# A change to a kernel

A Trainium2 kernel in Tile for eight cores. Each change is traced through the code before it is run; then its result is given, and at the end why.

## The inputs

From the reference program:

~~~python
kernel_name = 'mk_prb_d1_jaxref_r4_5e4d83'
~~~

The reference program's inputs, by name, type and shape, before any split over the cores:

~~~text
L0_attn_x: bfloat16 [2, 1024, 512]
L0_attn_Wq: bfloat16 [512, 512]
L0_attn_Wk: bfloat16 [512, 512]
L0_attn_Wv: bfloat16 [512, 512]
L0_attn_Wg: bfloat16 [512, 512]
L0_attn_Wo: bfloat16 [512, 512]
L0_attn_gamma: bfloat16 [512]
L0_attn_beta: bfloat16 [512]
L0_ffn_up_kernel: bfloat16 [512, 2048]
L0_ffn_up_bias: bfloat16 [2048]
L0_ffn_down_kernel: bfloat16 [2048, 512]
L0_ffn_down_bias: bfloat16 [512]
~~~

## The kernel

This version passes the check below. Parts that the changes do not touch are left out, as marked.

~~~python
from contextlib import ExitStack
import concourse.bass as bass
import concourse.tile as tile
from concourse import mybir
from concourse.libnrt import PhysicalAddress, get_dma_mask_from_physical, logical_to_physical_core_id
BF = mybir.dt.bfloat16
F32 = mybir.dt.float32
I16 = mybir.dt.int16
A = mybir.AluOpType
ACT = mybir.ActivationFunctionType
X = mybir.AxisListType.X
D = 512
# ... lines 13 to 24 left out
def kernel(tc: tile.TileContext, ins: dict, outs: list) -> None:
    nc = tc.nc
    x = ins["L0_attn_x"]
    out = outs[0]
    V, S, P, T = nc.vector, nc.scalar, nc.gpsimd, nc.tensor
    with (
        tc.sbuf_pool(name="sb", bufs=1) as sb,
        tc.psum_pool(name="pm", bufs=2) as pm,
        tc.psum_pool(name="pt", bufs=2) as pt,
# ... lines 34 to 47 stand in the diff
            up_n = mk([128, 4, 256], BF, "up_n")
            dn_n = mk([128, 2, 512], BF, "dn_n")
            wn = {nm: mk([128, 512], BF, "wn_" + nm) for nm in ("g", "v", "k", "q")}
            def load_w(nm):
                nc.scalar.dma_start(out=wn[nm][:], in_=ins["L0_attn_W" + nm][:, :])
# ... lines 53 to 65 left out
            nc.sync.dma_start(out=up_n[:], in_=ins["L0_ffn_up_kernel"].rearrange("(k p) f -> p k f", p=128))
            nc.sync.dma_start(out=dn_n[:], in_=ins["L0_ffn_down_kernel"].rearrange("(k p) f -> p k f", p=128))
            xo = mk([128, 2, 512], BF, "xo")
# ... lines 69 to 82 stand in the diff
                            pattern=[[-1, 128]], channel_multiplier=1)
            L = mk([128, 4, 32], BF, "Lmat")
            Lc = mk([128, 4, 32], BF, "Lc")
            P.memset(L[:], 1.0)
            P.affine_select(out=L[:], in_=L[:], compare_op=A.is_ge, fill=0.0, base=0,
                            pattern=[[32, 4], [1, 32]], channel_multiplier=-1)
            P.affine_select(out=L[:], in_=L[:], compare_op=A.is_ge, fill=0.0, base=-16,
                            pattern=[[-32, 4], [0, 32]], channel_multiplier=1)
            P.affine_select(out=L[:], in_=L[:], compare_op=A.is_ge, fill=0.0, base=31,
                            pattern=[[32, 4], [0, 32]], channel_multiplier=-1)
            P.memset(Lc[:], -1.0)
# ... lines 94 to 101 left out
            P.memset(H[:], 1.0)
            P.affine_select(out=H[:], in_=H[:], compare_op=A.is_ge, fill=0.0, base=0,
                            pattern=[[-16, 8]], channel_multiplier=1)
            P.affine_select(out=H[:], in_=H[:], compare_op=A.is_ge, fill=0.0, base=15,
                            pattern=[[16, 8]], channel_multiplier=-1)
            cm = mk([128, 4, 32], I16, "cmask")
            P.memset(cm[:], 1)
            cmask = mk([128, 8, 32], I16, "cmask8")
            for g in range(4):
                P.affine_select(out=cm[32 * g:32 * g + 32, 0, :], in_=cm[32 * g:32 * g + 32, 0, :],
                                compare_op=A.is_ge, fill=0, base=0, pattern=[[1, 32]], channel_multiplier=-1)
# ... lines 113 to 118 stand in the diff
            P.memset(nhalf[:], -0.5)
            dfull = [mk([128, 32, 17], F32, f"dfull{i}") for i in range(2)]
            M = [mk([128, 32, 17], F32, f"M{i}") for i in range(2)]
            Ts = [mk([128, 32, 17], BF, f"T{i}") for i in range(2)]
# ... lines 123 to 125 left out
            def quant(pq, wt, G, tag, E):
                am = mk([128, G, 4], F32, tag + "am")
                g = G // len(pq)
                for k, part in enumerate(pq):
# ... lines 130 to 144 left out
                xs = mk([128, G, 32, 4], BF, tag + "xs")
                E["xs"].tensor_tensor(out=xs[:], in0=wt, in1=over_rows(inv), op=A.mult)
# ... lines 147 to 165 left out
                qf = mk([128, G, 128], BF, tag + "qf")
                E["qf"].tensor_tensor(out=qf[:].rearrange("p g (j b) -> p g j b", j=32), in0=xs[:],
                                in1=over_rows(sc), op=A.mult)
                yield qf
            def steps(g, n):
                for _ in range(n):
                    r = next(g)
                return r
            def evac(eng, out, in_):
                return S.copy(out=out, in_=in_) if eng is S else eng.tensor_copy(out, in_)
# ... lines 176 to 188 left out
            q1 = mk([128, 1024], BF, "q1")
            k1 = mk([128, 1024], BF, "k1")
# ... lines 191 to 200 stand in the diff
                S.activation(out=mean[nm][:], in_=sm[:], func=ACT.Copy, scale=-1.0 / D)
            def shift(E, out, in_, col):
                if E is V:
                    V.tensor_scalar(out=out, in0=in_, scalar1=col, scalar2=None, op0=A.add)
                elif E is S:
                    S.activation(out=out, in_=in_, func=ACT.Identity, bias=col)
                else:
                    P.tensor_tensor(out=out, in0=in_, in1=col.to_broadcast([128, 512]), op=A.add)
            def w_centre(nm, E):
                shift(E, wc[nm][:], wn[nm][:], mean[nm][:])
            def w_transpose(nm):
                p_w = pw.tile([128, 4, 128], BF, name="p_w", tag="w")
                for kt in range(4):
                    T.transpose(p_w[:, kt, :], wc[nm][:, 128 * kt:128 * kt + 128], ident[:])
                psum["w" + nm] = p_w
            def w_evac(nm):
                S.activation(out=wT[:, :, wT_at[nm], :], in_=psum["w" + nm][:], func=ACT.Copy,
                             scale=-1.0 if nm == "g" else 1.0)
# ... lines 219 to 224 left out
            def x_evac(n0, eng):
                evac(eng, xT[:, :, 128 * n0:128 * n0 + 256].rearrange("p k (i t) -> p k i t", i=2), psum["x", n0][:])
            def gram(n0):
                p_gm = pw.tile([128, 2, 129], F32, name="p_gm", tag="w")
                for i in range(2):
                    for kt in range(4):
                        xs = xT[:, kt, 128 * (n0 + i):128 * (n0 + i) + 128]
                        T.matmul(p_gm[:, i, 0:128], lhsT=xs, rhs=xs, start=kt == 0, stop=kt == 3)
                    for kt in range(4):
                        xs = xT[:, kt, 128 * (n0 + i):128 * (n0 + i) + 128]
                        T.matmul(p_gm[:, i, 128:129], lhsT=xs, rhs=onesm[:, 0:1], start=kt == 0, stop=kt == 3)
                psum["gm", n0] = p_gm
            def sums(n0):
                p_gm = pw.tile([128, 2, 129], F32, name="p_gm", tag="w")
                for i in range(2):
                    for kt in range(4):
                        xs = xT[:, kt, 128 * (n0 + i):128 * (n0 + i) + 128]
                        T.matmul(p_gm[:, i, 128:129], lhsT=xs, rhs=onesm[:, 0:1], start=kt == 0, stop=kt == 3)
                psum["gm", n0] = p_gm
            def sums_read(n0):
# ... lines 245 to 251 stand in the diff
                    n = n0 + i
                    dj = mk([128, 128], F32, f"dj{n}")
                    V.scalar_tensor_tensor(out=dj[:], in0=psum["gm", n0][:, i, 0:128], scalar=1.0 / D, in1=ident[:],
                                           op0=A.mult, op1=A.mult, accum_out=ss[:, n:n + 1])
# ... lines 256 to 259 left out
            def rstd_a(hf):
                n4 = slice(4 * hf, 4 * hf + 4)
                V.scalar_tensor_tensor(out=m2[:, n4], in0=sx[:, n4], scalar=1.0 / (D * D), in1=sx[:, n4], op0=A.mult, op1=A.mult)
                V.scalar_tensor_tensor(out=ss[:, n4], in0=ss[:, n4], scalar=EPS, in1=m2[:, n4], op0=A.add, op1=A.subtract)
            def rstd_b(hf):
                n4 = slice(4 * hf, 4 * hf + 4)
                S.activation(out=lv[hf][:], in_=ss[:, n4], func=ACT.Ln)
                S.activation(out=rs[:, n4], in_=lv[hf][:], func=ACT.Exp, scale=-0.5)
            def rstd_c(hf):
                n4 = slice(4 * hf, 4 * hf + 4)
                V.scalar_tensor_tensor(out=rs2[:, n4], in0=rs[:, n4], scalar=32.0 ** -0.5, in1=rs[:, n4], op0=A.mult, op1=A.mult)
            def vg(n0):
# ... lines 272 to 278 left out
            def ez_read(n0):
                for n in (n0, n0 + 1):
                    S.activation(out=ez[:, n, :], in_=psum["vg", n0][:, n - n0, 128:256], func=ACT.Exp, scale=rs[:, n:n + 1])
            def vt_read(n0, E=V):
# ... lines 283 to 286 left out
                    V.tensor_scalar(out=vt[:, n, :], in0=psum["vg", n0][:, n - n0, 0:128], scalar1=rs2[:, n:n + 1],
                                    scalar2=None, op0=A.mult)
            def gate_clamp(hf):
                _, n4 = halves(hf)
                V.tensor_scalar(out=ez[:, n4, :], in0=ez[:, n4, :], scalar1=1e18, scalar2=None, op0=A.min)
            def gate(hf):
                _, n4 = halves(hf)
                S.activation(out=gt[:, n4, :], in_=ez[:, n4, :], func=ACT.Ln, bias=1.0)
            def decay(hf):
# ... lines 296 to 304 left out
            def en_read(hf):
                S.activation(out=en[:, halves(hf)[0]], in_=psum["b", hf][:], func=ACT.Exp, scale=1.0)
            def ep_read(hf):
                S.activation(out=ep[:, halves(hf)[0]], in_=psum["b", hf][:], func=ACT.Exp, scale=-1.0)
            def half_sums(hf):
                V.tensor_copy(hs[:, 32 * hf:32 * hf + 32], psum["h", hf][:].rearrange("p a b -> p (a b)"))
            ds = [mk([128, 16], F32, f"ds{hf}") for hf in range(2)]
            dd = [mk([128, 16], F32, f"dd{hf}") for hf in range(2)]
            def decay_sum(hf):
# ... lines 314 to 320 left out
            def decay_exp(hf):
                S.activation(out=dd[hf][:], in_=ds[hf][:], func=ACT.Exp, scale=-1.0)
            def decay_full(hf):
                P.tensor_copy(dfull[hf][:, :, 0:16], dd[hf][:].unsqueeze(1).to_broadcast([128, 32, 16]))
            def qk(nm, hf):
# ... lines 326 to 331 left out
            def qk_read(nm, hf):
                sl, _ = halves(hf)
                dst, e = (k1, en) if nm == "k" else (q1, ep)
                V.scalar_tensor_tensor(out=dst[:, sl], in0=e[:, sl], scalar=1e30, in1=psum[nm, hf][:],
                                       op0=A.min, op1=A.mult)
            def k_transpose(hf):
                p_kt = pt.tile([128, 4, 128], BF, name="p_kt", tag="tr")
                for i in range(4):
                    n = 4 * hf + i
                    T.transpose(p_kt[:, i, :], k1[:, 128 * n:128 * n + 128], ident[:])
                psum["kt", hf] = p_kt
            def k_evac(hf, E=S):
                evac(E, kt_[:, halves(hf)[1], :], psum["kt", hf][:])
            mvo = mk([128, 2, 2], F32, "mvo")
# ... lines 346 to 358 stand in the diff
                P.tensor_tensor(out=rso[:], in0=veo[:], in1=nhalf[:], op=A.pow)
            xn = [mk([128, 4, 32, 4], BF, f"xn{t}") for t in range(2)]
            def own_norm(t):
                V.tensor_scalar(out=xn[t][:], in0=xo[:, t, :].rearrange("p (k b j) -> p k j b", j=32, b=4),
                                scalar1=mvo[:, 0, t:t + 1], scalar2=rso[:, t:t + 1], op0=A.subtract, op1=A.mult)
            def own_transpose(t):
                p_x = pt.tile([128, 4, 128], BF, name="p_xn", tag="tr")
                for i in range(4):
                    T.transpose(p_x[:, i, :], xn[t][:, i].rearrange("p a b -> p (a b)"), ident[:])
                psum["xn", t] = p_x
            def own_evac(t, eng):
                evac(eng, xnT[:, :, 128 * t:128 * t + 128], psum["xn", t][:])
            ub = mk([128, 16], F32, "ub")
            ubp = mk([8, 2, 32, 4], BF, "ubp")
# ... lines 373 to 444 stand in the diff
            wt_dn = mk([128, 8, 32, 4], BF, "wt_dn")
            dn_src, qd = [], []
            def dn_transpose():
                p_dn = pq.tile([128, 8, 128], BF, name="p_dn", tag="q")
                dn_src.append(p_dn[:].rearrange("p g (b j) -> p g b j", j=32))
                for dq in range(4):
# ... lines 451 to 457 stand in the diff
                           in_=dn_src[0][:, 4 * ch:4 * ch + 4])
            def dn_back(ch):
                pb = pt.tile([128, 2, 256], BF, name="pb_dn", tag="tr")
                for fh in range(2):
                    for dq in range(2):
                        T.transpose(pb[:, fh, 128 * dq:128 * dq + 128], d_qf[ch][:, 2 * dq + fh, :], ident[:])
                psum["pd", ch] = pb
            def dn_pack(ch, E=S):
                evac(E, dnq[ch][:], psum["pd", ch][:].rearrange("p a b -> p (a b)"))
            def dn_send(ch):
                inc = cc.remote_dma_broadcast_einops(wdn[:, ch], dnq[ch][:], remote_sem=cc.sems[1 + ch],
                                                     repeat="R p c -> S p R c")
                cc.wait_inc(cc.sems[1 + ch], inc, acquire=[wdn[:, ch]])
            res = mk([128, 2, 512], BF, "res")
# ... lines 472 to 502 stand in the diff
                        yield c, c // 4, c % 4, slice(32 * (c % 4), 32 * (c % 4) + 32), slice(32 * h, 32 * h + 32), h
            def after(ins, done):
                tc.add_manual_dep(ins.ins, done.ins.name, mybir.DependencyInfo(
                    mybir.DependencyClass.Sync, mybir.DependencyReason.DATA),
                    reason="row tiles of one bank in turn")
            def scores(hf, done=()):
                done = list(done)
                for c, n, s, sp, hp, h in chunks(hf):
                    cs = slice(32 * c, 32 * c + 32)
                    m = T.matmul(GL[sp, h, 0, n, :], lhsT=k1[hp, cs], rhs=q1[hp, cs], start=True, stop=True)
# ... lines 513 to 518 left out
            def states_read(hf, E=S):
# ... lines 520 to 548 left out
            def inter(hf, marked):
                for c, n, s, sp, hp, h in chunks(hf):
                    if c == 0:
                        continue
                    st = Ts[0][hp, :, c - 1] if hf == 0 else Ts[1][hp, :, c - 16]
                    m = T.matmul(GL[hp, s, 0, n, :], lhsT=st, rhs=q1[hp, 32 * c:32 * c + 32], start=False,
# ... lines 555 to 558 left out
            def y_read(i, E):
                evac(E, y[i][:].rearrange("p n s t -> p s n t"), GL[:, 2 * i:2 * i + 2, 0, :])
            def y_send():
                inc_y = 0
# ... lines 563 to 570 stand in the diff
            ms = mk([128, 2, 2], F32, "ms")
            var = mk([128, 2], F32, "var")
            ry = mk([128, 2], F32, "ry")
            att = mk([128, 2, 512], F32, "att")
            def y_square(E=V):
                if E is S:
                    S.activation(out=ysq[:], in_=yr[:], func=ACT.Square)
                else:
                    E.tensor_tensor(out=ysq[:], in0=yr[:], in1=yr[:], op=A.mult)
            def y_sums():
                p_s = pt.tile([128, 2, 2], F32, name="p_s", tag="tr")
                for t in range(2):
                    for k, src in enumerate((yr, ysq)):
                        for j in range(4):
                            T.matmul(p_s[:, k, t:t + 1], lhsT=src[:, 4 * t + j, :], rhs=onesm[:, 0:1], start=j == 0, stop=j == 3)
                psum["ps"] = p_s
            e2 = mk([128, 2], F32, "e2")
            def y_eps():
                P.tensor_scalar(out=e2[:], in0=veo[:], scalar1=EPS, scalar2=None, op0=A.mult)
            def y_var():
                p_s = psum["ps"]
                V.tensor_copy(ms[:], p_s[:])
                V.scalar_tensor_tensor(out=var[:], in0=ms[:, 0, :], scalar=-1.0 / (D * D), in1=ms[:, 0, :], op0=A.mult, op1=A.mult)
                V.scalar_tensor_tensor(out=var[:], in0=ms[:, 1, :], scalar=1.0 / D, in1=var[:], op0=A.mult, op1=A.add)
# ... lines 595 to 606 stand in the diff
                return c0 % 256, slice(c0, c0 + (128 if z else 256))
            def down(ch, t, z=""):
                if ("d", t) not in psum:
                    psum["d", t] = po.tile([128, 512], F32, name=f"p_d{t}")
                o, cs = part(ch, z)
                for r in range(8):
                    for fh in range(2):
                        w0 = 256 * fh + o
                        T.matmul(psum["d", t][:, cs], lhsT=hT[:, 2 * r + fh, 128 * t:128 * t + 128],
                                 rhs=wdn[:, ch, r, w0:w0 + cs.stop - cs.start], start=r == 0 and fh == 0,
                                 stop=r == 7 and fh == 1)
            def result(ch, t, z=""):
                _, cs = part(ch, z)
                V.tensor_tensor(out=res[:, t, cs], in0=psum["d", t][:, cs], in1=att[:, t, cs], op=A.add)
# ... lines 621 to 623 left out
            ):
                def psum_pools(*names):
                    return [stack.enter_context(tc.psum_pool(name=nm, bufs=n)) for nm, n in names]
                pw, pq = psum_pools(("pw", 2), ("pq", 2))
                p_dummy = pm.tile([128, 512], F32, name="p_dummy", tag="mm")
# ... lines 629 to 874 stand in the diff
~~~

## The check

Each version is built for the chip and then run in the instruction-level simulator with its race detector on. The run must end, and the outputs must be finite and agree with the reference within bounds. A version can fail by a data race, a semaphore race, a deadlock, NaN or inf, wrong values, a read of memory that it has not written, or a refusal by the build. The simulator fills memory that was never written with NaN and refuses most reads of bytes that still belong to an earlier tile. Tile gives a tile its slot at its first write; tiles of one tag take their slots in the order in which the code first writes them, while other ready work may be reordered; a deadlock over slots is found when the kernel is built.

## Change 1, to the kernel above

~~~diff
--- before.py
+++ after.py
@@ -34,14 +34,14 @@
     ):
         def mk(shape, dt, name):
             return sb.tile(shape, dt, name=name)
-        wup = mk([128, 8, 1024], BF, "wup")
+        wup = mk([128, 2, 8, 512], BF, "wup")
         wdn = mk([128, 2, 8, 512], BF, "wdn")
         yr = mk([128, 8, 128], BF, "yr")
         gath = mk([128, 8, 2, 512], BF, "gath")
         with tc.collective(
             replica_groups=[list(range(8))],
             shared_outs=[wup[:], wdn[:], yr[:], gath[:]],
-            sems=9,
+            sems=10,
         ) as cc:
             pid = nc.sync.partition_id()
             bidx = nc.sync.snap(pid // 4)
@@ -69,14 +69,14 @@
             nc.sync.dma_start(
                 out=xo[:], in_=x[:, bass.ds(pid * 128, 128), :].rearrange("b p d -> p b d"))
             ubr = mk([8, 256], BF, "ubr")
-            dbb = mk([128, 512], BF, "dbb")
-            gbc = mk([128, 512], BF, "gbc")
-            bbc = mk([128, 512], BF, "bbc")
+            gbr = mk([8, 128], BF, "gbr")
+            dbr = mk([1, 512], BF, "dbr")
             nc.sync.dma_start(out=ubr[:], in_=ins["L0_ffn_up_bias"].rearrange("(r f) -> r f", r=8))
+            nc.sync.dma_start(out=gbr[0:4, :], in_=ins["L0_attn_gamma"].rearrange("(r f) -> r f", r=4))
+            nc.sync.dma_start(out=gbr[4:8, :], in_=ins["L0_attn_beta"].rearrange("(r f) -> r f", r=4))
+            nc.sync.dma_start(out=dbr[:], in_=ins["L0_ffn_down_bias"].rearrange("(o f) -> o f", o=1))
             wo_n = mk([128, 4, 512], BF, "wo_n")
             nc.sync.dma_start(out=wo_n[:], in_=ins["L0_attn_Wo"].rearrange("(k p) f -> p k f", p=128))
-            for row, nm in ((gbc, "L0_attn_gamma"), (bbc, "L0_attn_beta"), (dbb, "L0_ffn_down_bias")):
-                nc.sync.dma_start(out=row[:], in_=ins[nm][:].partition_broadcast(128))
             ident = mk([128, 128], BF, "ident")
             P.memset(ident[:], 0.0)
             P.affine_select(out=ident[:], in_=ident[:], compare_op=A.not_equal, fill=1.0, base=0,
@@ -113,6 +113,9 @@
             V.tensor_copy(cmask[:], cm[:, 0:1, :].to_broadcast([128, 8, 32]))
             onesm = mk([128, 128], BF, "onesm")
             P.memset(onesm[:], 1.0)
+            sel = mk([1, 2], BF, "sel")
+            P.memset(sel[:, 0:1], 0.0)
+            P.memset(sel[:, 1:2], 1.0)
             Asb = mk([128, 4, 8, 32], BF, "Asb")
             V.memset(Asb[:], 0.0)
             nhalf = mk([128, 2], F32, "nhalf")
@@ -191,10 +194,10 @@
             kt_ = mk([128, 8, 128], BF, "k1t")
             hs = mk([128, 64], F32, "hs")
             mean = {}
+            junk = mk([128, 512], BF, "junk")
             psum = {}
             wc = {nm: mk([128, 512], BF, "wc_" + nm) for nm in "gvkq"}
             def w_mean(nm):
-                junk = mk([128, 512], BF, "junk" + nm)
                 sm = mk([128, 1], F32, "wsum" + nm)
                 S.activation(out=junk[:], in_=wn[nm][:], func=ACT.Copy, accum_out=sm[:])
                 mean[nm] = mk([128, 1], F32, "wnm" + nm)
@@ -245,7 +248,6 @@
                 V.tensor_copy(sx[:, n0:n0 + 2], psum["gm", n0][:, :, 128])
             def x_square(n0):
                 for n in (n0, n0 + 1):
-                    junk = mk([128, 512], BF, f"junkx{n}")
                     S.activation(out=junk[:], in_=xb[:, n, :], func=ACT.Square, scale=D ** -0.5, accum_out=ss[:, n:n + 1])
             def gram_read(n0):
                 for i in range(2):
@@ -346,13 +348,19 @@
             rso = mk([128, 2], F32, "rso")
             veo = mk([128, 2], F32, "veo")
             xnT = mk([128, 4, 256], BF, "xnT")
-            so = mk([128, 2, 2], F32, "so")
             def own_sum(i):
                 t, k = i // 2, i % 2
-                junk = mk([128, 512], BF, f"junko{i}")
-                S.activation(out=junk[:], in_=xo[:, t, :], func=(ACT.Copy, ACT.Square)[k], accum_out=so[:, k, t:t + 1])
+                S.activation(out=junk[:], in_=xo[:, t, :], func=(ACT.Copy, ACT.Square)[k], scale=(1.0 / D, D ** -0.5)[k],
+                             accum_out=mvo[:, k, t:t + 1])
+            def own_bn(t):
+                st = mk([128, 6], F32, f"bst{t}")
+                mv = mk([128, 2], F32, f"bmv{t}")
+                V.bn_stats(out=st[:], in_=xo[:, t, :])
+                V.bn_aggr(out=mv[:], in_=st[:])
+                V.tensor_copy(mvo[:, 0, t:t + 1], mv[:, 0:1])
+                V.scalar_tensor_tensor(out=mvo[:, 1, t:t + 1], in0=mv[:, 0:1], scalar=mv[:, 0:1], in1=mv[:, 1:2],
+                                       op0=A.mult, op1=A.add)
             def own_stats():
-                P.tensor_scalar(out=mvo[:], in0=so[:], scalar1=1.0 / D, scalar2=None, op0=A.mult)
                 P.tensor_tensor(out=veo[:], in0=mvo[:, 0, :], in1=mvo[:, 0, :], op=A.mult)
                 P.tensor_tensor(out=veo[:], in0=mvo[:, 1, :], in1=veo[:], op=A.subtract)
                 P.tensor_scalar(out=veo[:], in0=veo[:], scalar1=EPS, scalar2=None, op0=A.add)
@@ -373,72 +381,52 @@
             def ub_pack(E=P):
                 E.tensor_copy(ubp[:], ubr[:].rearrange("p (h b j) -> p h j b", j=32, b=4))
             def vectors():
-                p_g = pt.tile([128, 16], BF, name="p_g", tag="tr")
+                p_g = pt.tile([128, 24], BF, name="p_g", tag="tr")
                 for fh in range(2):
                     T.transpose(p_g[:, 8 * fh:8 * fh + 8], ubp[:, fh].rearrange("p a b -> p (a b)"), ident[0:8, 0:8])
+                T.transpose(p_g[:, 16:24], gbr[:], ident[0:8, 0:8])
                 psum["vec"] = p_g
             def vectors_read():
                 p_g = psum["vec"]
                 V.tensor_copy(ub[:], p_g[:, 0:16])
-            wog = mk([128, 4, 512], BF, "wog")
+                V.tensor_copy(gf[:], p_g[:, 16:20])
+                V.tensor_copy(gb[:].rearrange("p c t -> p t c"), p_g[:, 16:24].rearrange("p (t c) -> p t c", t=2))
+            gf = mk([128, 4], F32, "gf")
+            gb = mk([128, 4, 2], BF, "gb")
+            woT = mk([128, 4, 512], BF, "woT")
             wgT = mk([128, 4, 512], BF, "wgT")
-            gs = mk([128, 4], F32, "gs")
-            bs = mk([128, 4], F32, "bs")
-            gneg = mk([128, 4], F32, "gneg")
-            bcol = mk([128, 4], BF, "bcol")
-            wob = [mk([128, 512], BF, f"wob{o}") for o in range(4)]
-            def times(o, mode, out, row, acc):
-                if mode == 0:
-                    V.scalar_tensor_tensor(out=out, in0=wo_n[:, o, :], scalar=1.0, in1=row[:], op0=A.mult, op1=A.mult,
-                                           accum_out=acc[:, o:o + 1])
+            cb = mk([2, 512], BF, "cb")
+            def wo_transpose(ct):
+                p_w = pt.tile([128, 4, 128], BF, name="p_wo", tag="tr")
+                for o in range(4):
+                    T.transpose(p_w[:, o, :], wo_n[:, o, 128 * ct:128 * ct + 128], ident[:])
+                psum["wo", ct] = p_w
+            def wo_evac(ct, eng):
+                evac(eng, woT[:, ct, :], psum["wo", ct][:].rearrange("p a b -> p (a b)"))
+            def wo_gamma(ct, E):
+                if E is S:
+                    S.activation(out=wgT[:, ct, :], in_=woT[:, ct, :], func=ACT.Copy, scale=gf[:, ct:ct + 1])
                 else:
-                    P.tensor_tensor(out=out, in0=wo_n[:, o, :], in1=row[:], op=A.mult)
-            def wo_gamma(o, mode):
-                times(o, mode, wog[:, o, :], gbc, gs)
-            def wo_beta(o, mode):
-                times(o, mode, wob[o][:], bbc, bs)
-            def row_sum(in_, acc, name):
-                junk = mk([128, 512], BF, name)
-                S.activation(out=junk[:], in_=in_, func=ACT.Copy, accum_out=acc)
-            def wo_gamma_sum(o):
-                row_sum(wog[:, o, :], gs[:, o:o + 1], f"junkgs{o}")
-            def wo_beta_sum(o):
-                row_sum(wob[o][:], bs[:, o:o + 1], f"junkbs{o}")
-            def wo_means():
-                P.tensor_scalar(out=gneg[:], in0=gs[:], scalar1=-1.0 / D, scalar2=None, op0=A.mult)
-            def wo_centre(o, E):
-                shift(E, wog[:, o, :], wog[:, o, :], gneg[:, o:o + 1])
-            def wo_transpose(o):
-                p_w = pt.tile([128, 4, 128], BF, name="p_wo", tag="tr")
+                    V.tensor_scalar(out=wgT[:, ct, :], in0=woT[:, ct, :], scalar1=gf[:, ct:ct + 1], scalar2=None, op0=A.mult)
+            def const_rows():
+                psum["cb"] = pt.tile([2, 512], F32, name="p_cb", tag="tr")
                 for ct in range(4):
-                    T.transpose(p_w[:, ct, :], wog[:, o, 128 * ct:128 * ct + 128], ident[:])
-                psum["wo", o] = p_w
-            def wo_evac(o, eng):
-                evac(eng, wgT[:, :, 128 * o:128 * o + 128], psum["wo", o][:])
-            bias_sb = mk([128, 512], F32, "bias_sb")
-            xob = mk([128, 2, 512], F32, "xob")
-            def bias_col():
-                P.tensor_copy(bcol[:], bs[:])
-            def bias():
-                psum["bi"] = pt.tile([128, 4, 128], F32, name="p_bi", tag="tr")
-                for o in range(4):
-                    T.matmul(psum["bi"][:, o, :], lhsT=bcol[:, o:o + 1].to_broadcast([128, 128]), rhs=ident[:],
-                             start=True, stop=True)
-            def bias_read():
-                V.tensor_tensor(out=bias_sb[:], in0=psum["bi"][:].rearrange("p o c -> p (o c)"), in1=dbb[:], op=A.add)
-            def xo_bias(t, E=P):
-                E.tensor_tensor(out=xob[:, t, :], in0=xo[:, t, :], in1=bias_sb[:], op=A.add)
+                    T.matmul(psum["cb"][:], lhsT=gb[:, ct, :], rhs=woT[:, ct, :], start=ct == 0, stop=False)
+                T.matmul(psum["cb"][:], lhsT=sel[:], rhs=dbr[:], start=False, stop=True)
+            def const_rows_read(E):
+                evac(E, cb[:], psum["cb"][:])
             hT = mk([128, 16, 256], BF, "hT")
-            def up(r):
+            def up(fh, g):
                 p_u = pm.tile([128, 2, 256], F32, name="p_u", tag="mm")
-                for fh in range(2):
+                for k in range(2):
                     for i in range(4):
-                        o = i * 256 + fh * 128
-                        T.matmul(p_u[:, fh, :], lhsT=wup[:, r, o:o + 128], rhs=xnT[:, i, :], start=i == 0, stop=i == 3)
-                psum["u", r] = p_u
-            def gelu(r):
-                for fh in range(2):
-                    S.activation(out=hT[:, 2 * r + fh, :], in_=psum["u", r][:, fh, :], func=ACT.Gelu_apprx_tanh,
+                        T.matmul(p_u[:, k, :], lhsT=wup[:, fh, 2 * g + k, 128 * i:128 * i + 128], rhs=xnT[:, i, :],
+                                 start=i == 0, stop=i == 3)
+                psum["u", fh, g] = p_u
+            def gelu(fh, g):
+                for k in range(2):
+                    r = 2 * g + k
+                    S.activation(out=hT[:, 2 * r + fh, :], in_=psum["u", fh, g][:, k, :], func=ACT.Gelu_apprx_tanh,
                                  bias=ub[:, 8 * fh + r:8 * fh + r + 1])
             dnq = [mk([128, 512], BF, f"dnq{ch}") for ch in range(2)]
             d_qf = [None, None]
@@ -451,7 +439,7 @@
                     for fh in range(2):
                         T.transpose(p_dn[:, 2 * dq + fh, :], dn_n[:, fh, 128 * dq:128 * dq + 128], ident[:])
                 for ch in range(2):
-                    qd.append(quant([dn_src[0][:, 4 * ch:4 * ch + 4]], wt_dn[:, 4 * ch:4 * ch + 4], 4, f"d{ch}", ({"xs": P, "as": P, "qf": V}, {"xs": V, "as": P, "qf": V})[ch]))
+                    qd.append(quant([dn_src[0][:, 4 * ch:4 * ch + 4]], wt_dn[:, 4 * ch:4 * ch + 4], 4, f"d{ch}", ({"xs": V, "as": P, "qf": P}, {"xs": P, "as": V, "qf": V})[ch]))
             def dn_copy():
                 for ch in range(2):
                     S.copy(out=wt_dn[:, 4 * ch:4 * ch + 4].rearrange("p g j b -> p g b j"),
@@ -472,31 +460,30 @@
             warm = mk([128, 512], BF, "warm")
             wt_up = mk([128, 8, 32, 4], BF, "wt_up")
             up_src = []
+            qu, u_qf = [None, None], [None, None]
             def up_transpose(nh):
                 p_up = pq.tile([128, 4, 128], BF, name="p_up", tag="q")
                 for kt in range(4):
                     T.transpose(p_up[:, kt, :], up_n[:, kt, 128 * nh:128 * nh + 128], ident[:])
                 up_src.append(p_up[:].rearrange("p g (b j) -> p g b j", j=32))
+                qu[nh] = quant([up_src[-1]], wt_up[:, 4 * nh:4 * nh + 4], 4, f"u{nh}", ({"xs": P, "as": P, "qf": P}, {"xs": P, "as": V, "qf": P})[nh])
+                src[nh] = up_src[-1]
+            src = [None, None]
             def up_copy(nh):
-                S.copy(out=wt_up[:, 4 * nh:4 * nh + 4].rearrange("p g j b -> p g b j"), in_=up_src[nh])
-            upq = mk([128, 4, 2, 32, 4], BF, "upq")
-            pb_up = []
-            def up_back(u_qf):
-                for i in range(2):
-                    pb = (pq, pt)[i].tile([128, 2, 256], BF, name="pb_up", tag=("q", "tr")[i])
-                    for k in range(2):
-                        for nh in range(2):
-                            T.transpose(pb[:, k, 128 * nh:128 * nh + 128], u_qf[:, 4 * nh + 2 * i + k, :], ident[:])
-                    pb_up.append(pb)
-            def up_pack(i, eng):
-                for k in range(2):
-                    evac(eng, upq[:, 2 * i + k].rearrange("p h j b -> p h b j"),
-                         pb_up[i][:, k].rearrange("p (h b j) -> p h b j", j=32, h=2))
-            def up_send():
+                S.copy(out=wt_up[:, 4 * nh:4 * nh + 4].rearrange("p g j b -> p g b j"), in_=src[nh])
+            upq = mk([128, 2, 4, 32, 4], BF, "upq")
+            pb_up = [None, None]
+            def up_back(nh):
+                pb_up[nh] = pt.tile([128, 4, 128], BF, name="pb_up", tag="tr")
+                for kt in range(4):
+                    T.transpose(pb_up[nh][:, kt, :], u_qf[nh][:, kt, :], ident[:])
+            def up_pack(nh, eng):
+                evac(eng, upq[:, nh].rearrange("p k j b -> p k b j"), pb_up[nh][:].rearrange("p k (b j) -> p k b j", j=32))
+            def up_send(nh):
                 inc_u = cc.remote_dma_broadcast_einops(
-                    wup[:], upq[:].rearrange("p i h j b -> p (i h j b)"), remote_sem=cc.sems[0],
+                    wup[:, nh], upq[:, nh].rearrange("p i j b -> p (i j b)"), remote_sem=cc.sems[3 + nh],
                     repeat="R p c -> S p R c")
-                cc.wait_inc(cc.sems[0], inc_u, acquire=[wup[:]])
+                cc.wait_inc(cc.sems[3 + nh], inc_u, acquire=[wup[:, nh]])
             def chunks(hf):
                 for c in range(16 * hf, 16 * hf + 16):
                     for h in range(4):
@@ -563,8 +550,8 @@
                 for i in range(2):
                     inc_y += cc.remote_dma_broadcast_einops(
                         yr[:, :, 64 * i:64 * i + 64], y[i][:].rearrange("p n s t -> p (n s t)"),
-                        remote_sem=cc.sems[3], rearrange="R p (S t) -> S p R t")
-                cc.wait_inc(cc.sems[3], inc_y, acquire=[yr[:]])
+                        remote_sem=cc.sems[0], rearrange="R p (S t) -> S p R t")
+                cc.wait_inc(cc.sems[0], inc_y, acquire=[yr[:]])
             def gelu_table():
                 S.preload_act_table_set("gelu_apprx_tanh_and_others")
             ysq = mk([128, 8, 128], BF, "ysq")
@@ -595,12 +582,26 @@
                 V.tensor_tensor(out=var[:], in0=var[:], in1=e2[:], op=A.add)
             def y_rstd():
                 P.tensor_tensor(out=ry[:], in0=var[:], in1=nhalf[:], op=A.pow)
+            ycol = mk([128, 2, 2], BF, "ycol")
+            yrow = mk([2, 2, 128], BF, "yrow")
+            def y_cols():
+                P.tensor_scalar(out=ycol[:, :, 0], in0=ms[:, 0, :], scalar1=-1.0 / D, scalar2=None, op0=A.mult)
+                P.tensor_tensor(out=ycol[:, :, 1], in0=var[:], in1=ry[:], op=A.mult)
+            def y_rows():
+                p_r = pt.tile([2, 2, 128], BF, name="p_r", tag="tr")
+                for t in range(2):
+                    T.transpose(p_r[:, t, :], ycol[:, t, :], ident[:])
+                psum["rt"] = p_r
+            def y_rows_read():
+                V.tensor_copy(yrow[:], psum["rt"][:])
             def attn(t):
                 psum["o", t] = po.tile([128, 512], F32, name=f"p_o{t}")
                 for j in range(4):
-                    T.matmul(psum["o", t][:], lhsT=yr[:, 4 * t + j, :], rhs=wgT[:, j, :], start=j == 0, stop=j == 3)
+                    T.matmul(psum["o", t][:], lhsT=yr[:, 4 * t + j, :], rhs=wgT[:, j, :], start=j == 0, stop=False)
+            def attn_fin(t):
+                T.matmul(psum["o", t][:], lhsT=yrow[:, t, :], rhs=cb[:], start=False, stop=True)
             def attn_read(t):
-                V.scalar_tensor_tensor(out=att[:, t, :], in0=psum["o", t][:], scalar=ry[:, t:t + 1], in1=xob[:, t, :],
+                V.scalar_tensor_tensor(out=att[:, t, :], in0=psum["o", t][:], scalar=ry[:, t:t + 1], in1=xo[:, t, :],
                                        op0=A.mult, op1=A.add)
             def part(ch, z):
                 c0 = 256 * ch + (128 if z == "b" else 0)
@@ -629,246 +630,241 @@
                 V.memset(warm[:], 0.0)
                 for _ in range(5):
                     T.matmul(p_dummy[:], lhsT=warm[:, 0:128], rhs=warm[:], start=True, stop=True)
-                qu = quant(up_src, wt_up[:], 8, "u", {"xs": P, "as": V, "qf": V})
                 w_mean("g")
                 w_mean("v")
+                w_centre("g", V)
+                w_transpose("g")
                 w_mean("k")
-                w_centre("v", V)
                 x_transpose(0)
-                w_centre("g", P)
+                w_evac("g")
+                w_centre("v", P)
                 w_mean("q")
-                w_transpose("v")
                 x_evac(0, V)
                 x_transpose(2)
-                w_evac("v")
+                w_centre("q", S)
                 gram(0)
-                w_centre("q", P)
+                w_centre("k", P)
                 x_evac(2, V)
-                w_transpose("g")
+                x_square(4)
+                w_transpose("v")
                 gram_read(0)
                 x_transpose(4)
-                w_evac("g")
-                w_centre("k", P)
                 x_transpose(6)
-                x_evac(4, V)
                 gram(2)
-                x_evac(6, S)
+                x_evac(4, S)
+                x_evac(6, V)
+                up_transpose(0)
+                gram_read(2)
+                up_transpose(1)
+                w_evac("v")
+                steps(qu[0], 1)
+                up_copy(1)
+                vg(0)
+                rstd_a(0)
+                up_copy(0)
+                steps(qu[1], 1)
+                own_sum(3)
+                ub_pack()
+                own_sum(0)
+                sums(4)
+                own_bn(1)
                 vg(2)
-                gram_read(2)
-                rstd_a(0)
+                own_sum(1)
+                sums_read(4)
+                rstd_b(0)
+                steps(qu[0], 3)
+                own_stats()
                 gram(6)
-                rstd_b(0)
+                ez_read(0)
+                steps(qu[1], 3)
+                rstd_c(0)
                 ez_read(2)
-                gram(4)
-                rstd_c(0)
-                ub_pack()
+                vt_read(0)
+                w_transpose("k")
+                wo_transpose(3)
+                vt_read(2, S)
                 gram_read(6)
-                own_sum(1)
-                up_transpose(0)
-                up_transpose(1)
-                vt_read(2)
-                own_sum(0)
-                gram_read(4)
-                vg(0)
-                own_sum(2)
-                steps(qu, 1)
-                up_copy(1)
+                wo_transpose(1)
+                vg(4)
+                y_eps()
+                w_evac("k")
+                gate_clamp(0)
+                steps(qu[1], 1)
+                own_norm(0)
+                wo_evac(3, S)
+                own_norm(1)
+                qk("k", 0)
+                gate(0)
+                steps(qu[0], 1)
+                rstd_a(1)
+                wo_evac(1, S)
+                steps(qu[1], 3)
+                rstd_b(1)
+                decay(0)
+                ez_read(4)
+                steps(qu[1], 2)
+                own_transpose(0)
                 vg(6)
-                rstd_a(1)
-                vt_read(0)
-                up_copy(0)
-                rstd_b(1)
-                steps(qu, 1)
+                ep_read(0)
+                rstd_c(1)
+                steps(qu[1], 2)
+                vt_read(4, S)
+                half_sums(0)
+                steps(qu[0], 3)
+                u_qf[1] = steps(qu[1], 1)
+                wo_transpose(2)
+                en_read(0)
                 dn_transpose()
-                wo_beta(2, 1)
+                own_evac(0, V)
+                wo_evac(2, S)
+                w_transpose("q")
+                qk_read("k", 0)
                 ez_read(6)
-                rstd_c(1)
-                steps(qu, 3)
-                w_transpose("k")
-                ez_read(0)
-                vectors()
-                w_transpose("q")
+                own_transpose(1)
+                steps(qu[0], 2)
+                up_back(1)
                 steps(qd[0], 1)
-                steps(qu, 1)
-                w_evac("k")
-                vg(4)
-                vectors_read()
                 w_evac("q")
+                qk("k", 1)
+                up_pack(1, S)
+                own_evac(1, V)
+                gate_clamp(1)
+                dn_copy()
+                k_transpose(0)
+                steps(qd[0], 3)
+                wo_transpose(0)
+                decay_sum(0)
+                qk("q", 0)
+                k_evac(0, V)
+                up_send(1)
+                decay_exp(0)
+                wo_evac(0, V)
+                gate(1)
+                decay_full(0)
+                steps(qu[0], 2)
+                vt_read(6, S)
                 steps(qd[1], 1)
-                wo_beta_sum(2)
-                vt_read(6)
-                qk("k", 0)
-                ez_read(4)
+                decay(1)
+                u_qf[0] = steps(qu[0], 1)
+                qk("q", 1)
+                qk_read("q", 0)
+                en_read(1)
+                ep_read(1)
                 steps(qd[1], 3)
-                gate_clamp(0)
-                dn_copy()
-                wo_beta(3, 1)
-                qk("q", 1)
-                vt_read(4)
-                steps(qu, 3)
-                gate(0)
-                qk("k", 1)
-                wo_beta(0, 1)
-                wo_beta_sum(3)
-                gate_clamp(1)
-                own_sum(3)
-                steps(qu, 2)
-                decay(0)
-                wo_gamma(1, 1)
-                qk("q", 0)
-                gate(1)
-                ep_read(0)
-                own_stats()
-                half_sums(0)
-                steps(qu, 2)
-                decay(1)
-                en_read(0)
-                decay_sum(0)
-                wo_gamma_sum(1)
-                u_qf = steps(qu, 1)
-                en_read(1)
-                qk_read("k", 0)
-                up_back(u_qf)
-                ep_read(1)
-                y_eps()
-                half_sums(1)
-                wo_gamma(0, 1)
-                own_norm(0)
-                k_transpose(0)
-                up_pack(1, S)
-                qk_read("q", 1)
-                up_pack(0, S)
-                own_transpose(0)
-                decay_sum(1)
-                decay_exp(0)
-                own_norm(1)
-                wo_gamma_sum(0)
-                up_send()
-                decay_full(0)
-                own_evac(0, V)
-                decay_exp(1)
-                gelu_table()
                 qk_read("k", 1)
-                wo_gamma(2, 1)
-                qk_read("q", 0)
-                decay_full(1)
-                k_evac(0, V)
-                wo_beta_sum(0)
+                up_back(0)
+                steps(qd[1], 1)
                 stack.close()
                 (pg,) = psum_pools(("pg", 1))
                 GL = pg.tile([128, 4, 2, 8, 32], F32, name="GL")
                 scores(0)
-                steps(qd[0], 3)
+                up_pack(0, S)
+                half_sums(1)
                 states(0)
-                wo_gamma_sum(2)
-                wo_gamma(3, 0)
+                qk_read("q", 1)
+                vectors()
+                states_read(0)
                 k_transpose(1)
-                steps(qd[0], 1)
-                own_transpose(1)
-                states_read(0)
-                wo_beta(1, 0)
-                own_evac(1, S)
+                decay_sum(1)
+                up_send(0)
+                up(1, 3)
+                vectors_read()
+                decay_exp(1)
+                gelu_table()
                 k_evac(1, V)
-                wo_means()
-                bias_col()
-                steps(qd[0], 3)
-                wo_centre(3, S)
-                bias()
-                wo_centre(2, S)
-                wo_centre(1, V)
-                steps(qd[0], 2)
-                wo_transpose(3)
+                decay_full(1)
+                wo_gamma(2, V)
                 mask(0)
-                wo_centre(0, S)
-                bias_read()
+                const_rows()
+                wo_gamma(0, V)
+                gelu(1, 3)
+                wo_gamma(3, V)
+                wo_gamma(1, V)
+                steps(qd[1], 3)
                 scores(1)
                 states(1)
+                const_rows_read(V)
+                up(1, 1)
                 scan(0)
-                wo_transpose(1)
                 states_read(1)
-                up(5)
-                wo_evac(1, S)
-                xo_bias(1)
+                up(0, 0)
+                gelu(1, 1)
                 mask(1)
-                steps(qd[0], 2)
                 scan(1)
-                xo_bias(0)
-                up(4)
-                gelu(5)
+                up(1, 2)
+                gelu(0, 0)
                 intra(0)
                 intra(1)
-                d_qf[0] = steps(qd[0], 1)
-                gelu(4)
-                steps(qd[1], 1)
-                up(0)
-                wo_evac(3, V)
-                steps(qd[1], 3)
-                dn_back(0)
-                gelu(0)
+                steps(qd[1], 2)
+                gelu(1, 2)
                 marker()
-                up(2)
-                dn_pack(0, V)
-                dn_send(0)
+                up(0, 3)
+                steps(qd[0], 1)
                 marked = marker_read()
                 steps(qd[1], 2)
-                wo_transpose(2)
-                gelu(2)
-                wo_transpose(0)
-                wo_evac(2, V)
+                steps(qd[0], 3)
+                up(0, 2)
+                gelu(0, 3)
+                d_qf[1] = steps(qd[1], 1)
+                steps(qd[0], 2)
+                dn_back(1)
+                gelu(0, 2)
                 inter(0, marked)
-                wo_evac(0, S)
+                dn_pack(1, V)
                 inter(1, marked)
-                steps(qd[1], 2)
-                up(3)
-                d_qf[1] = steps(qd[1], 1)
+                dn_send(1)
+                steps(qd[0], 2)
+                d_qf[0] = steps(qd[0], 1)
+                up(0, 1)
                 y_read(0, S)
                 y_read(1, S)
-                up(6)
-                gelu(3)
+                up(1, 0)
+                gelu(0, 1)
                 y_send()
                 stack.close()
                 (po,) = psum_pools(("po", 1))
-                dn_back(1)
-                gelu(6)
-                up(1)
-                dn_pack(1)
-                up(7)
-                gelu(1)
-                y_square(P)
-                attn(1)
-                gelu(7)
-                attn(0)
-                dn_send(1)
+                dn_back(0)
+                gelu(1, 0)
+                dn_pack(0, V)
+                dn_send(0)
+                down(1, 1)
+                y_square()
                 y_sums()
-                down(0, 1)
+                down(1, 0, 'a')
                 y_var()
                 y_rstd()
+                down(1, 0, 'b')
+                y_cols()
+                y_rows()
+                attn(0)
+                y_rows_read()
+                attn_fin(0)
+                attn(1)
+                attn_read(0)
+                result(1, 0, 'a')
+                attn_fin(1)
+                result(1, 0, 'b')
+                down(0, 1)
                 attn_read(1)
+                result(1, 1)
                 down(0, 0)
-                attn_read(0)
                 result(0, 1)
-                down(1, 1)
                 result(0, 0)
-                down(1, 0, 'a')
-                result(1, 1)
-                down(1, 0, 'b')
-                result(1, 0, 'a')
-                result(1, 0, 'b')
             for arm in tc.SwitchCoreId([mybir.EngineType.Pool, mybir.EngineType.SP], n=128):
                 first = arm.logical - arm.logical % 8
                 r = arm.logical % 8
                 dst = PhysicalAddress.from_phys(logical_to_physical_core_id(first))
-                for k, (c0, w, t) in enumerate(((0, 256, 1), (0, 256, 0), (256, 256, 1), (256, 128, 0), (384, 128, 0))):
+                for k, (c0, w, t) in enumerate(((256, 128, 0), (384, 128, 0), (256, 256, 1), (0, 256, 1), (0, 256, 0))):
                     cs = slice(c0, c0 + w)
                     if True:
                         if r:
-                            cc.remote_dma(gath[:, r, t, cs], res[:, t, cs], remote_sem=cc.sems[4 + k],
+                            cc.remote_dma(gath[:, r, t, cs], res[:, t, cs], remote_sem=cc.sems[5 + k],
                                           pid=dst.pnc, routing_id=dst.rid,
                                           dma_engine_mask=get_dma_mask_from_physical(int(arm), dst.phys))
                         else:
                             inc = sum(get_dma_mask_from_physical(logical_to_physical_core_id(first + o), dst.phys).bit_count()
                                       for o in range(1, 8))
-                            cc.wait_inc(cc.sems[4 + k], inc, acquire=[gath[:, 1:8, t, cs]])
+                            cc.wait_inc(cc.sems[5 + k], inc, acquire=[gath[:, 1:8, t, cs]])
                             nc.sync.dma_start(out=out[t, 0:128, cs], in_=res[:, t, cs])
                             nc.sync.dma_start(out=out[t, 128:1024, cs].rearrange("(r p) d -> p r d", p=128),
                                               in_=gath[:, 1:8, t, cs])
~~~

### Trace

1. Hunks in order.
   - `wup` becomes [128, 2, 8, 512] and `sems` goes from 9 to 10.
   - `gbr`, `dbr` replace three broadcast rows. `sel` is new.
   - `junk` is one shared tile.
   - `own_sum` accumulates straight into `mvo`, and `own_bn` is new.
   - `vectors` gains a third transpose. `gf`, `gb`, `woT`, `cb`, `const_rows` replace the centred-weight path.
   - `up`/`gelu` are indexed by (fh, g). The quantizer engines for `dn` change.
   - Up weights are quantized, packed and sent per half on `cc.sems[3 + nh]`. `y_send` moves to `cc.sems[0]`.
   - `ycol`, `yrow`, `attn_fin` are new, and `attn` no longer stops its group.
   - The whole schedule and the five output pieces are reordered, on `cc.sems[5 + k]`.

2. Semaphores. `y_send` uses 0; `dn_send` uses 1 and 2; `up_send` uses 3 and 4; the outputs use 5 to 9 for k = 0 to 4. That is ten indices, each with one wait, matching `sems=10`. No two of these uses share a slot, so a stray increment from another transfer cannot satisfy any of the waits.

3. Up layout. For nh = 0, `upq[:, 0]` is [128, 4, 32, 4], 512 columns per sender, and `wup[:, 0]` is [128, 8, 512] for eight senders. Row block i stands at columns 128i, which `up` reads as `wup[:, fh, 2 * g + k, 128 * i:128 * i + 128]`. At fh=1, g=3, k=1 the sender is 7, `hT` index 15 and bias column 15. The union over (fh, g) covers all 16 entries of `hT`. The calls are (1,3), (1,1), (0,0), (1,2), (0,3), (0,2), (0,1), (1,0): all eight, each with a `gelu`. `up_send(1)` precedes `up(1, 3)` and `up_send(0)` precedes `up(0, 0)`.

4. Are the generators run exactly to the yield of `qf`? The passing code gives `qd[0]` 1+3+1+3+2+2+1 = 13 steps for a one-part quantizer. Now `qu[0]` gets 1, 3, 1, 3, 2, 2, 1; `qu[1]` gets 1, 3, 1, 3, 2, 2, 1; `qd[0]` and `qd[1]` the same. All are 13, and each last call is the one assigned. The copy into `wt_up` comes after one step, whereas the passing code let `qd[1]` take four steps before `dn_copy()`, so the copy is not late. The new "qf" on gpsimd multiplies SBUF tiles only, which that engine can reach.

5. Own statistics. `own_sum(3)` has t=1, k=1 and writes `mvo[:, 1, 1:2]`; `own_sum(0)` and `own_sum(1)` write the t=0 column; `own_bn(1)` writes both t=1 entries. The double write of `mvo[:, 1, 1:2]` is the same tile, so Tile orders it, and mean·mean + var equals the mean square. All four entries exist before `own_stats()`. Square with scale `D ** -0.5` gives x²/D, so dropping the `P.tensor_scalar` is consistent.

6. Statistics of x. `sums(4)` writes only column 128 and `sums_read` reads only `[:, :, 128]`. `x_square(4)` writes `ss[:, 4]` and `ss[:, 5]` with x²/D. `gram_read(6)` supplies 6 and 7. All stand before `rstd_a(1)`, so no stale `ss` column is used. The shared `junk` is written only by ScalarE, under Tile tracking.

7. Constant rows. `gbr[0:4]` is gamma, `gbr[4:8]` beta; the transpose puts them in columns 16:20 and 20:24 of `p_g`, as `gf` and `gb` take them. 24 bf16 columns are 48 bytes, even counts, in one bank. `p_cb` [2, 512] F32 is 2048 bytes, one bank. The group has `start=ct == 0`, then four adds; `sel` = (0, 1) adds `dbr` to row 1 only. Row 0 is Σγ·Wo, row 1 is β·Wo + bias.

8. Algebra. `ycol` holds −mean and var·ry = √var. `attn_fin` adds −mean·cb0 + √var·cb1 and `attn_read` multiplies by ry: the centred term plus the bias, with `xo` as residual. This equals the earlier centred weights plus `xob`, with bf16 rounding of small terms. `wgT` is indexed [c, ct, o·128+p] as before. Transposes are bf16 to bf16: `p_r` matches `ycol`. The operands of `attn_fin` have two partitions each.

9. Does the short contraction (K=1, K=2) into a bank filled by K=128 matmuls collide? The Trainium skill's tensor-engine page says matmuls start and complete in program order, and that LDWEIGHTS overlap needs a differing row group; the K=128 matmul occupies all of them. The PSUM page's collision case is different row tiles of one tiling mode. A full-height matmul followed by one at row 0 is not that case.

10. Open groups in `po`. Each `p_o{t}` and `p_d{t}` is its own bank. `down(1, 0, 'a')` ends before 'b' clears the bits, and clearing leaves data in place, so `result(1, 0, 'a')` reads whole sums. `down(0, 0)` likewise leaves columns 256:512.

11. Slots of tag "tr", two, from the printed lines: wo3, wo1, own0, wo2, own1, up1, k0, wo0, up0, vectors, k1, cb, dn1, dn0, y_sums, y_rows. Among these, at each third tile the one two earlier has had its read emitted: `wo_evac(3)` before own0, `own_evac(0)` before own1, `up_pack(1)` before k0, `up_pack(0)` before k1, `vectors_read` before cb, `y_var` needed only after. Tag "q", from the printed lines: p_up, p_up, p_dn; `up_copy(0)` and the first quantizer step release the first. Tag "w", from the printed lines: g, gm0, v, gm2, sums4, gm6, k, q; `sums_read(4)` precedes the `k` tile and `gram_read(6)` precedes `q`. No cycle among these.

12. After the first `stack.close()`, `half_sums(1)` and `qk_read("q", 1)` now read PSUM. Are those tiles in a closed pool? The lines allocating `psum["h", hf]`, `psum["b", hf]` and `psum[nm, hf]` are left out, so this place, and any slot order against them, stays undecided. Nothing printed puts them in `pw` or `pq`. If `h` is in "tr", `half_sums(1)` still stands before `vectors`, two tiles later. `up_pack(0)` after the close reads `pt`, which is open.

13. Data order elsewhere. `w_mean` precedes each `w_centre`; `w_evac` precedes each use; `gate_clamp` follows its `ez_read`s; `qk_read("q", 1)` precedes `scores(1)`; `decay_exp(1)` precedes `gelu_table()`. Each `result` precedes the output loop, and pieces (256,128,0), (384,128,0), (256,256,1), (0,256,1), (0,256,0) cover both t halves once.

14. Weighing. No fault follows from the printed lines. The riskiest new access is the late `qk_read("q", 1)` after the pools close, only partly visible; for the new arithmetic, `attn_fin` is closed by `start=False, stop=True` on an own bank after `y_rows_read`. The forecast is a pass, with the left-out allocations as the main doubt.

Verdict before the run: it passes the check (chance of passing: 75 in 100).

### Result

The version passed the check.

## Why change 1 passed

A near version deadlocked:

~~~text
concourse.bass_interp.DeadlockException: Deadlock detected!
 Core 0 deadlocked waiting for Sem97 (barrier_Pool_Activation_PE_DVE_SP_release), sem=0 is_ge 1 in instruction I-5519
 Core 0 deadlocked waiting for Sem96 (barrier_Pool_Activation_PE_DVE_SP_gather), sem=3 is_ge 4 in instruction I-5527
~~~

From that version to this one:

~~~diff
--- before.py
+++ after.py
@@ -865,5 +865,5 @@
                             inc = sum(get_dma_mask_from_physical(logical_to_physical_core_id(first + o), dst.phys).bit_count()
                                       for o in range(1, 8))
-                            cc.wait_inc(cc.sems[4 + k], inc, acquire=[gath[:, 1:8, t, cs]])
+                            cc.wait_inc(cc.sems[5 + k], inc, acquire=[gath[:, 1:8, t, cs]])
                             nc.sync.dma_start(out=out[t, 0:128, cs], in_=res[:, t, cs])
                             nc.sync.dma_start(out=out[t, 128:1024, cs].rearrange("(r p) d -> p r d", p=128),
~~~

Moving the up weights to one send per half gives `up_send` two slots, `remote_sem=cc.sems[3 + nh]`, that is 3 and 4. The five output pieces therefore had to move from `cc.sems[4 + k]` to `cc.sems[5 + k]` in two places: the sender's `remote_sem=cc.sems[5 + k]` and core 0's `cc.wait_inc(cc.sems[5 + k], inc, ...)`. Changing only one was the easiest break; here both read 5 + k, slots 5 to 9, within `sems=10`.

The near version differs only in the wait, `cc.sems[4 + k]`. For k = 0 it announces `inc` on slot 4, on top of the count `up_send(1)` already announced there. No output piece increments slot 4, so that total cannot be reached. For k = 1 to 4 the wait watches the slot of piece k - 1, and nothing waits on slot 9.

The rule for `wait_inc` as called here: it holds no engine itself; later accesses of the `acquire=` buffers wait for the count. Here that is the sync DMA whose source is `gath[:, 1:8, t, cs]`. The message fits: core 0's gather stands at `sem=3 is_ge 4`, so one engine never arrived, likely SP, and I-5519 waits for the release. A hang of the near version on a chip is not run.

The trace in hindsight. The forecast was right. Step 2 decided it: outputs on 5 to 9, ten slots, one wait each, though it quoted neither the sender's nor the waiter's line, and step 14 named `qk_read("q", 1)` and `attn_fin` as riskiest instead.

Step 4, "comes after one step": true for `up_copy(0)`; `up_copy(1)` is called before `steps(qu[1], 1)`, after zero steps.

Step 11, "`up_pack(1)` before k0": k0 follows own1, up1, so the one two earlier is own1, read by `own_evac(1, V)`, which precedes `k_transpose(0)`.

Steps 4, 11 and 12 rest partly on left-out lines. The pass settles step 12's doubt about closed pools and the slot-order doubt.

To carry over. When a change adds a semaphore slot and renumbers the others, list for each slot every sender's `remote_sem` and every `wait_inc`, evaluate the indices for all loop values, and check that each announced count has senders on that same slot.
